# A change to a kernel

A Trainium2 kernel in raw Bass for eight cores. Each change is traced through the code before it is run; then its result is given, and at the end why.

## The inputs

From the reference program:

~~~python
kernel_name = 'mk_seq_postln_d1_jaxref_2048_ff2b0a'
def setup_inputs(seed: int = 0):
    np.random.seed(seed)
    _w = jnp.asarray
    def _L0_attn_setup():
        import jax, jax.numpy as jnp
        import numpy as np
        H = 16
        KVH = 4
        D = 128
        HID = 2048
        EPS = 1e-06
        GROUPS = H // KVH
        def elu_plus_one(x):
            return jax.nn.elu(x) + 1.0
        def _repeat_kv(x, b, s):
            x = x.reshape(b, s, KVH, 1, D)
            x = jnp.broadcast_to(x, (b, s, KVH, GROUPS, D))
            return x.reshape(b, s, H * D)
        def _split_heads(x, b, s, nh):
            return x.reshape(b, s, nh, D).transpose(0, 2, 1, 3)
        key = jax.random.key(seed)
        ks = jax.random.split(key, 8)
        s = 0.02
        return {'hidden_states': jax.random.normal(ks[0], (2, 4096, HID), jnp.float32), 'Wq': jax.random.normal(ks[1], (H * D, HID), jnp.float32) * s, 'bq': jnp.zeros((H * D,), jnp.float32), 'Wk': jax.random.normal(ks[2], (KVH * D, HID), jnp.float32) * s, 'bk': jnp.zeros((KVH * D,), jnp.float32), 'Wv': jax.random.normal(ks[3], (KVH * D, HID), jnp.float32) * s, 'bv': jnp.zeros((KVH * D,), jnp.float32), 'Wo': jax.random.normal(ks[4], (HID, H * D), jnp.float32) * s}
    _L0_attn_in = _L0_attn_setup()
    def _L0_ffn_setup():
        import jax, jax.numpy as jnp
        import numpy as np
        D_MODEL = 2048
        D_FF = 8192
        def absmean_quant(w):
            scale = jnp.mean(jnp.abs(w))
            mask = (jnp.abs(w) >= scale * 0.7).astype(w.dtype)
            return jnp.sign(w) * mask
        key = jax.random.key(seed)
        k_x, k_w1, k_w2 = jax.random.split(key, 3)
        x = jax.random.normal(k_x, (4, 4096, D_MODEL), dtype=jnp.float32)
        w1 = jax.random.normal(k_w1, (D_FF, D_MODEL), dtype=jnp.float32)
        b1 = jnp.zeros((D_FF,), dtype=jnp.float32)
        w2 = jax.random.normal(k_w2, (D_MODEL, D_FF), dtype=jnp.float32)
        b2 = jnp.zeros((D_MODEL,), dtype=jnp.float32)
        return {'x': x, 'w1': w1, 'b1': b1, 'w2': w2, 'b2': b2}
    _L0_ffn_in = _L0_ffn_setup()
    _d = {
        "L0_attn_hidden_states": _L0_attn_in["hidden_states"],
        "L0_attn_Wq": _L0_attn_in["Wq"],
        "L0_attn_bq": _L0_attn_in["bq"],
        "L0_attn_Wk": _L0_attn_in["Wk"],
        "L0_attn_bk": _L0_attn_in["bk"],
        "L0_attn_Wv": _L0_attn_in["Wv"],
        "L0_attn_bv": _L0_attn_in["bv"],
        "L0_attn_Wo": _L0_attn_in["Wo"],
        "L0_ffn_w1": _L0_ffn_in["w1"],
        "L0_ffn_b1": _L0_ffn_in["b1"],
        "L0_ffn_w2": _L0_ffn_in["w2"],
        "L0_ffn_b2": _L0_ffn_in["b2"],
    }
    _x0 = _d["L0_attn_hidden_states"]
    _d["L0_attn_hidden_states"] = jax.random.normal(jax.random.fold_in(jax.random.key(seed), 1), (4, 4096, 2048), dtype=_x0.dtype)
    del _x0
    return _d
~~~

## The kernel

This version passes the check below. Parts that the changes do not touch are left out, as marked.

~~~python
import contextlib
import numpy as np
import concourse.bass as bass
import concourse.mybir as mybir
from concourse.bass_utils import run_bass_kernel_spmd
F32 = mybir.dt.float32
BF16 = mybir.dt.bfloat16
# ... lines 8 to 13 stand in the diff
EPS_LN = 1e-5
CBAR = float(np.float32(0.7978845608))
K2048 = CBAR * 2048.0
C24 = float(2.0 ** -24)
# ... lines 18 to 20 left out
KB = 1024
# ... lines 22 to 60 left out
W1_PRE = 4
PRE_ITEM = [48, 52, 56, 60]
# ... lines 63 to 70 stand in the diff
    def din(name, shape):
        return nc.dram_tensor(name, shape, F32, kind="ExternalInput").ap()
# ... lines 73 to 85 left out
    out = nc.dram_tensor("out", [2048, 2048], F32, kind="ExternalOutput").ap()
    x1s = nc.dram_tensor("x1s", [16, 128, 2048], F32, kind="Internal").ap()
# ... lines 88 to 93 stand in the diff
    MA = nc.alloc_sbuf_tensor("MA", [128, 4096], F32)
    MB = nc.alloc_sbuf_tensor("MB", [128, 4096], F32)
    MC = nc.alloc_sbuf_tensor("MC", [128, 3072], F32)
    r1, r1f = R1.ap(), R1.bitcast(F32).ap()
    r3, r3f, r38 = R3.ap(), R3.bitcast(F32).ap(), R3.bitcast(FP8).ap()
    r18 = R1.bitcast(FP8).ap()
    rw, rwf, rw8 = RW.ap(), RW.bitcast(F32).ap(), RW.bitcast(FP8).ap()
    maf, mab = MA.ap(), MA.bitcast(BF16).ap()
    mbf, mbb, mb8 = MB.ap(), MB.bitcast(BF16).ap(), MB.bitcast(FP8).ap()
# ... lines 103 to 108 stand in the diff
    bq_sb = nc.alloc_sbuf_tensor("bq_sb", [128, 16], F32).ap()
    bq1_sb = nc.alloc_sbuf_tensor("bq1_sb", [128, 16], F32).ap()
    b1_sb = nc.alloc_sbuf_tensor("b1_sb", [128, 64], F32).ap()
    stats = nc.alloc_sbuf_tensor("stats", [128, 8 * 24], F32).ap()
    mv = nc.alloc_sbuf_tensor("mv", [128, 16], F32).ap()
    lnv = nc.alloc_sbuf_tensor("lnv", [128, 8], F32).ap()
    rstd = nc.alloc_sbuf_tensor("rstd", [128, 8], F32).ap()
    thr = nc.alloc_sbuf_tensor("thr", [128, 8], F32).ap()
# ... lines 117 to 122 stand in the diff
    def x_oth(blk, dc):
        return r3[:, blk * 8192 + dc * 512: blk * 8192 + (dc + 1) * 512]
    def x_own(t, dc):
        return r1[:, t * 8192 + dc * 512: t * 8192 + (dc + 1) * 512]
    def x_quarter(blk, q):
        base = r3 if blk < 4 else r1
# ... lines 129 to 134 left out
    def stage(j):
        return maf[:, j * 2048:(j + 1) * 2048] if j < 2 else mbf[:, 0:2048]
# ... lines 137 to 178 left out
    def wo_sb(ic, g):
        base, o = (rw, 0) if g < 2 else (r1, 0)
        o += ic * 1024 + (g % 2) * 512
        return base[:, o:o + 512]
    def wo_pair(half, pr):
        base, o = (rw, 0) if half == 0 else (r1, 0)
# ... lines 185 to 190 left out
    def w1q_sb(k):
        return mc8[:, (k % 4) * 2048:(k % 4 + 1) * 2048]
# ... lines 193 to 209 stand in the diff
    def b_raw(k, i):
        base, o = raw_at(k, i)
        return {"r3": r38, "mb": mb8, "r1": r18}[base][:, o:o + 2 * KB]
    def b_s1(k):
        return r38[:, (48 + 2 * k) * KB:(50 + 2 * k) * KB]
    def b_s6(k):
# ... lines 216 to 260 stand in the diff
        return zrow(tt)[:, g * 512:(g + 1) * 512]
    def st2(c, g):
# ... lines 263 to 281 left out
    def hb_half(P, half):
        base, o = (rw, 13312) if P == 0 else (r1, 30720)
# ... lines 284 to 290 left out
    def sems(name, n):
        return [sem(f"{name}{i}") for i in range(n)]
    d_bq, d_b1, d_bk, d_bv, d_b2 = [sem(n) for n in ("d_bq", "d_b1", "d_bk", "d_bv", "d_b2")]
    d_wk, d_wv, d_x0, d_xq = sems("d_wk", 4), sems("d_wv", 4), sems("d_x0_", 4), sems("d_xq", 4)
    d_x = sems("d_x", 8)
    d_st = sems("d_st", 3)
    d_h = sems("d_h", 3)
    d_wq = sems("d_wq", 3)
# ... lines 299 to 319 stand in the diff
    def n_m(u, i):
        return 7 * (u - NU_CL) + i
# ... lines 322 to 327 left out
    HF, H21, H12, H22 = range(1, 5)
    def n_h(u, i):
        return 4 * u + i
    def n_hs(j):
        return 16 * (j + 1)
# ... lines 333 to 345 left out
    def w_half(u):
        return w_tile(NW_FULL + u // 2)[:, (u % 2) * 1024:(u % 2 + 1) * 1024]
# ... lines 348 to 371 stand in the diff
    C_BASE = [sum(4 if m in CLASSICAL else 12 for m in range(n)) for n in range(NQ2 + 1)]
    T_BASE = [sum(n_prod(y // 4) for y in range(x)) for x in range(65)]
# ... lines 374 to 383 left out
    STRASSEN_X = [x for x in range(64) if x // 4 not in CLASSICAL]
    def n_as(x, i):
        return 4 * STRASSEN_X.index(x) + i
    def n_bz(n):
        return 4 * (n + 1)
# ... lines 389 to 406 stand in the diff
        e.dma_start(out=bvbc, in_=bv).then_inc(d_bv, 16)
        e.dma_start(out=bq_sb, in_=bq).then_inc(d_bq, 16)
# ... lines 409 to 411 left out
        def load_w(i):
            if W_PREV[i] >= 0:
                e.wait_ge(a_abs, W_PREV[i] + 1)
            e.dma_start(out=stage(w_slot(i)), in_=w_tile(i)).then_inc(d_st[w_slot(i)], 16)
# ... lines 416 to 445 left out
        def load_pre(r):
            if r == 0:
                e.wait_ge(a_abs, NW_ALL)
            elif r == 1:
                e.wait_ge(d_x1[2], 16 * 5)
            else:
                e.wait_ge(v_p2, r - 1)
# ... lines 453 to 493 stand in the diff
                    load_half(h + 3)
            if u == PRE_U0 - 1:
                load_pre(0)
                load_pre(1)
            if 1 <= u <= 59:
                load_w1(4 + u)
# ... lines 500 to 540 stand in the diff
            if q >= 1:
                e.dma_start(out=rw[:, q * 2048:(q + 1) * 2048], in_=wkh[q]).then_inc(d_wk[q], 16)
# ... lines 543 to 548 left out
        e.affine_select(ident, ident, pattern=[[-1, 128]], compare_op=ALU.is_equal, fill=0.0,
                        base=0, channel_multiplier=1).then_inc(p_id)
# ... lines 551 to 585 left out
        def sum_block(j, i):
            a11, a12 = w_half_block(2 * j, 0), w_half_block(2 * j, 1)
            a21, a22 = w_half_block(2 * j + 1, 0), w_half_block(2 * j + 1, 1)
            if i == Q5:
# ... lines 590 to 593 left out
                if j >= 4:
                    e.wait_ge(t_m, n_m(2 * (j - 2) + 1, M3))
                e.tensor_tensor(w_sum(j, 0), a11, a12, ALU.add, saturate=False).then_inc(p_q)
            else:
                if i == Q1:
                    if j < 3:
                        e.wait_ge(v_w1, 2 * j + 2)
                    else:
                        e.wait_ge(p_w1, n_w1(2 * j + 1))
                x, y, op, k = {Q1: (a11, a22, ALU.add, 1), Q6: (a21, a11, ALU.subtract, 2),
                               Q7: (a12, a22, ALU.subtract, 3), Q2: (a21, a22, ALU.add, 4)}[i]
# ... lines 605 to 619 stand in the diff
            j, P = u // 2, u % 2
            if j + 1 < 32:
                if j + 1 >= 3:
                    join_w1(2 * (j + 1) + P)
                for i in (Q5,) if P == 0 else (Q1, Q6, Q7, Q2):
                    sum_block(j + 1, i)
# ... lines 626 to 659 stand in the diff
            e.wait_ge(v_sv, sc + 1)
            for h in range(4):
# ... lines 662 to 854 left out
        def bank_free(n, i):
            m = P_BASE[n] + i
            if m >= 8:
                e.wait_ge(v_c, n_free(m - 8))
            elif m == 0:
                e.wait_ge(v_q, n_q(62, VC22))
            elif m == 1:
                e.wait_ge(a_c, n_c(63, C1))
                e.wait_ge(v_q, n_q(63, VF2))
            elif m == 2:
                e.wait_ge(a_c, n_c(63, C4))
            elif m == 3:
                e.wait_ge(a_c, n_c(63, C5))
            else:
# ... lines 869 to 889 stand in the diff
                for o in range(2):
                    i = 2 * tt + o
                    if s == 0:
                        bank_free(n, i)
                    for kk in range(2):
                        for fh in range(2):
                            for j in range(4):
                                b = kk * 2048 + fh * 1024 + j * 256 + tt * 128
                                ins = e.matmul(PB[z_bank(n, i)], a_raw(x)[:, b:b + 128],
                                               b_raw(2 * s + kk, 2 * o + fh)[:, j * 512:(j + 1) * 512],
                                               start=(s == 0 and kk + fh + j == 0),
                                               stop=(s == 3 and kk + fh + j == 5))
# ... lines 902 to 915 stand in the diff
                        e.wait_ge(v_as, n_as(x, a))
# ... lines 917 to 930 left out
                ins.then_inc(t_z)
# ... lines 932 to 937 left out
    def vector_program(e):
        e.wait_ge(d_wk[0], 16)
        e.tensor_copy(rw[:, 0:2048], stage(0)).then_inc(v_wk)
        e.wait_ge(v_wk, 1)
# ... lines 942 to 947 stand in the diff
        e.wait_ge(d_bk, 16)
# ... lines 949 to 955 stand in the diff
            e.wait_ge(t_k, sc + 1)
# ... lines 957 to 961 left out
        def make_sk(sc):
            e.wait_ge(v_kb, sc + 1)
            e.wait_ge(a_e, sc + 1)
# ... lines 965 to 1037 left out
        def ternary_w1(k):
# ... lines 1039 to 1044 left out
            e.wait_ge(v_b, k + 1)
            e.scalar_tensor_tensor(w1q_sb(k), stage(k % 2), thr[:, 1:2], b8t,
                                   ALU.is_ge, ALU.subtract, saturate=False).then_inc(v_w1)
        def mask_w1(k):
# ... lines 1049 to 1051 left out
            else:
                e.wait_ge(t_m, n_m(2 * (k // 2 - 2) + 1, M3))
            e.tensor_scalar(w1q_u(k), stage(k % 2), thr[:, 0:1], BITS_N, ALU.is_le, ALU.mult)
            if k == 6:
# ... lines 1056 to 1074 stand in the diff
            e.wait_ge(v_y, j + 1)
            e.bn_stats(st(c, g), yslot(c)[:, g * 512:(g + 1) * 512]).then_inc(v_bn)
            if j in ENDS:
                e.wait_ge(v_bn, j + 1)
                if c >= 2:
                    e.wait_ge(a_rs, c - 1)
                e.bn_aggr(mv[:, 2 * (c % 2):2 * (c % 2) + 2], st_all(c)).then_inc(v_ag)
        def finish_chunk(c):
            e.wait_ge(a_rs, c + 1)
            e.tensor_scalar(yslot(c), yslot(c), mv[:, 2 * (c % 2):2 * (c % 2) + 1],
                            rstd[:, c % 2:c % 2 + 1], ALU.subtract, ALU.mult).then_inc(v_x1)
# ... lines 1086 to 1133 left out
        for u in range(NU_CL, NU):
# ... lines 1135 to 1148 left out
            e.tensor_tensor(tq(u, 0), PB[m_bank(u, M6)], tq(u, 0), ALU.add).then_inc(v_q)
            e.wait_ge(t_m, n_m(u, M7))
            e.wait_ge(v_q, n_q(u, VF2))
            e.tensor_tensor(tq(u, 3), PB[m_bank(u, M7)], tq(u, 3), ALU.add).then_inc(v_q)
            e.wait_ge(t_m, n_m(u, M2))
            e.tensor_tensor(tq(u, 1), PB[m_bank(u, M2)], tq(u, 1), ALU.add).then_inc(v_q)
            e.wait_ge(v_q, n_q(u, VH1))
            e.tensor_tensor(tq(u, 0), tq(u, 0), PB[m_bank(u, M2)], ALU.subtract).then_inc(v_q)
            if u == THR2_QUAD - 1:
                begin_threshold(1)
            if 0 <= u - PRE_U0 < N_PRE:
# ... lines 1160 to 1170 stand in the diff
                            ALU.add).then_inc(v_as)
# ... lines 1172 to 1189 stand in the diff
            e.bn_stats(st2(c, g), cslot(n, tt, o)).then_inc(v_bz)
        def post_classical(n):
            e.wait_ge(d_zp, n_zp(n))
            for i in range(4):
                e.wait_ge(t_z, T_BASE[4 * n + 3] + i + 1)
                c = cslot(n, i // 2, i % 2)
                e.tensor_tensor(c, PB[z_bank(n, i)], c, ALU.add).then_inc(v_c)
                if i >= 1:
                    stats_of(n, (i - 1) // 2, (i - 1) % 2, i)
                if n >= 8 and i == 3:
                    aggregate(n, 0)
            stats_of(n, 1, 1, 4)
            if n >= 8:
                aggregate(n, 1)
# ... lines 1204 to 1247 left out
        def normalise_z(n, tt):
            t = 2 * (n - 8) + tt
            e.wait_ge(v_lt, t + 1)
            e.wait_ge(a_rs2, t + 1)
            for o, m in ((0, 2048),) if t < 15 else ((0, 1024), (1024, 1024)):
                z = zrow(tt)[:, o:o + m]
                e.tensor_scalar(z, z, mv[:, 2 * tt:2 * tt + 1], rstd[:, tt:tt + 1],
                                ALU.subtract, ALU.mult).then_inc(v_ln)
        e.wait_ge(v_q, n_q(NU - 1, VC22))
        for x in range(64):
            n = x // 4
            if x + 1 in STRASSEN_X:
                a_sums(x + 1)
# ... lines 1261 to 1297 stand in the diff
        def abs_tile(i):
            j = w_slot(i)
            e.wait_ge(d_st[j], N_W[i])
            e.activation(stage(j), stage(j), AF.Abs, accum_out=wsum[:, i:i + 1]).then_inc(a_abs)
        def abs_half(u):
            e.wait_ge(d_h[u % 3], 16 * (u // 3 + 1))
            i = NW_FULL + u
            e.activation(stage_half(u), stage_half(u), AF.Abs, accum_out=wsum[:, i:i + 1]).then_inc(a_abs)
        e.wait_ge(v_init, 6)
# ... lines 1307 to 1336 left out
        def chunk_rstd(c):
# ... lines 1338 to 1342 left out
            e.activation(lnv[:, c % 2:c % 2 + 1], mv[:, 2 * (c % 2) + 1:2 * (c % 2) + 2], AF.Ln,
                         bias=c_eps_ln).then_inc(a_ls)
            e.wait_ge(a_ls, c + 1)
            e.activation(rstd[:, c % 2:c % 2 + 1], lnv[:, c % 2:c % 2 + 1], AF.Exp,
                         scale=-0.5).then_inc(a_rs)
# ... lines 1348 to 1367 left out
        def gelu(u, half, par, src):
# ... lines 1369 to 1373 left out
            e.activation(hb(P, half, par), src.rearrange("p (qd t) -> p qd t", qd=2), AF.Gelu,
                         bias=b1_sb[:, 2 * j + par:2 * j + par + 1]).then_inc(a_h)
# ... lines 1376 to 1385 left out
                abs_half(h)
        def neg_w2(r):
# ... lines 1388 to 1402 stand in the diff
                e.wait_ge(a_h, n_h(u - 2, H22))
            e.activation(tq(u, slot), PB[m_bank(u, i)], AF.Copy).then_inc(a_c)
        for u in range(NU_CL, NU):
            halves = list(w_behind_u(u))
            if u > NU_CL:
                e.wait_ge(v_q, n_q(u - 1, VC12))
# ... lines 1409 to 1430 left out
        e.wait_ge(v_q, n_q(NU - 1, VC12))
        gelu(NU - 1, 1, 0, tq(NU - 1, 2))
        e.wait_ge(v_q, n_q(NU - 1, VC22))
        gelu(NU - 1, 1, 1, tq(NU - 1, 0))
        store_hid(NU - 1, 1)
        def prefill(n):
            p, t = n // 8, n % 8
            if n == 0:
# ... lines 1439 to 1451 stand in the diff
                c = 2 * t + tt
                e.dma_start(out=zrow(tt)[:, p * 1024:(p + 1) * 1024],
                            in_=x1s[c, :, p * 1024:(p + 1) * 1024]).then_inc(d_zp, 16)
                if p == 1:
                    e.dma_start(out=zrow(tt)[:, 0:1024], in_=zs[c, :, 0:1024]).then_inc(d_zp, 16)
        def store_z(n):
            e.wait_ge(v_c, C_BASE[n + 1])
            for tt in range(2):
                e.dma_start(out=zs[2 * n + tt, :, 0:1024], in_=zrow(tt)[:, 0:1024]).then_inc(d_zs, 16)
        def rstd_z(t):
            tt = t % 2
            e.wait_ge(v_lt, t + 1)
            if t >= 2:
                e.wait_ge(v_ln, t - 1)
            else:
                e.wait_ge(v_x1, NCH)
            e.activation(lnv[:, tt:tt + 1], mv[:, 2 * tt + 1:2 * tt + 2], AF.Ln, bias=c_eps_ln).then_inc(a_ls2)
            e.wait_ge(a_ls2, t + 1)
            e.activation(rstd[:, tt:tt + 1], lnv[:, tt:tt + 1], AF.Exp, scale=-0.5).then_inc(a_rs2)
        def store_out(t):
            for o, m in ((0, 2048),) if t < 15 else ((0, 1024), (1024, 1024)):
# ... lines 1473 to 1486 stand in the diff
            rstd_z(2 * (n - 8) + 1)
            store_out(2 * (n - 8))
# ... lines 1489 to 1500 left out
def kernel(L0_attn_hidden_states, L0_attn_Wq, L0_attn_bq, L0_attn_Wk,
# ... lines 1502 to 1514 left out
    w2_h = contig(f32(L0_ffn_w2).T.reshape(16, 4, 128, 4, 512).transpose(3, 0, 2, 1, 4)
# ... lines 1516 to 1541 left out
~~~

## The check

Each version is built for the chip and then run in the instruction-level simulator with its race detector on. The run must end, and the outputs must be finite and agree with the reference within bounds. A version can fail by a data race, a semaphore race, a deadlock, NaN or inf, wrong values, a read of memory that it has not written, or a refusal by the build. The simulator fills memory that was never written with NaN and refuses most reads of bytes that still belong to an earlier tile.

## Change 1, to the kernel above

~~~diff
--- before.py
+++ after.py
@@ -8,6 +8,7 @@
 FP8 = mybir.dt.float8e4
 U8 = mybir.dt.uint8
 I32 = mybir.dt.int32
+U16 = mybir.dt.uint16
 AF = mybir.ActivationFunctionType
 ALU = mybir.AluOpType
 EPS_ATTN = 1e-6
@@ -63,8 +64,11 @@
 N_PRE = 26
 PRE_U0 = 38
 NQ2 = 16
-CLASSICAL = (0, 1, 8)
+CLASSICAL = (0, 1)
+X_CODE = 6
 BITS_P, BITS_N = 56.0, 184.0
+STEP = 16.0
+OFFSET = float(0x2020)
 def build_nc():
     nc = bass.Bass("TRN2", target_bir_lowering=False)
     es = contextlib.ExitStack()
@@ -88,6 +92,7 @@
     hd = nc.dram_tensor("hd", [8, 128, 64 * 256], BF16, kind="Internal").ap()
     zs = nc.dram_tensor("zs", [16, 128, 2048], F32, kind="Internal").ap()
     w2qd = nc.dram_tensor("w2qd", [64, 128, 2048], FP8, kind="Internal").ap()
+    w2sd = nc.dram_tensor("w2sd", [24, 128, 2048], FP8, kind="Internal").ap()
     R1 = nc.alloc_sbuf_tensor("R1", [128, 32768], BF16)
     R3 = nc.alloc_sbuf_tensor("R3", [128, 32768], BF16)
     RW = nc.alloc_sbuf_tensor("RW", [128, 16384], BF16)
@@ -103,6 +108,7 @@
     mcf, mcb, mc8 = MC.ap(), MC.bitcast(BF16).ap(), MC.bitcast(FP8).ap()
     r1u, r3u, rwu, mbu, mcu = [t.bitcast(U8).ap() for t in (R1, R3, RW, MB, MC)]
     r1i, r3i, rwi, mbi, mci = [t.bitcast(I32).ap() for t in (R1, R3, RW, MB, MC)]
+    r1h, mch = R1.bitcast(U16).ap(), MC.bitcast(U16).ap()
     ident = nc.alloc_sbuf_tensor("ident", [128, 128], BF16).ap()
     kvsb = nc.alloc_sbuf_tensor("kvsb", [128, 512], BF16).ap()
     ksrep = nc.alloc_sbuf_tensor("ksrep", [128, 512], BF16).ap()
@@ -117,6 +123,7 @@
     c_none = nc.alloc_sbuf_tensor("c_none", [128, 1], F32).ap()
     c_eps_at = nc.alloc_sbuf_tensor("c_eps_at", [128, 1], F32).ap()
     c_eps_ln = nc.alloc_sbuf_tensor("c_eps_ln", [128, 1], F32).ap()
+    c_pair = nc.alloc_sbuf_tensor("c_pair", [128, 1], F32).ap()
     PBt = [nc.alloc_psum_tensor(f"PB{i}", [128, 512], F32) for i in range(8)]
     PB = [t.ap() for t in PBt]
     PBb = [t.bitcast(BF16).ap() for t in PBt]
@@ -193,17 +200,15 @@
     def w2_tile(r):
         pair, k, i = r // 32, (r % 32) // 4, r % 4
         return w2h[2 * pair + i // 2, 2 * k + i % 2]
-    def pm_u(i):
-        return mbu[:, 8 * KB:10 * KB] if i % 2 == 0 else mcu[:, 8 * KB:10 * KB]
-    def pm_i(i):
-        return mbi[:, 2 * KB:2 * KB + 512] if i % 2 == 0 else mci[:, 2 * KB:2 * KB + 512]
+    pm1_u, pm1_i = mbu[:, 8 * KB:10 * KB], mbi[:, 2 * KB:2 * KB + 512]
+    pm2_u, pm2_i = mcu[:, 8 * KB:10 * KB], mci[:, 2 * KB:2 * KB + 512]
     def w1q_u(k):
         return mcu[:, (k % 4) * 2048:(k % 4 + 1) * 2048]
     def w1q_i(k):
         return mci[:, (k % 4) * 512:(k % 4 + 1) * 512]
     def raw_at(k, i):
         if k == 0:
-            return ("mb", (10 + 2 * i) * KB) if i < 3 else ("r1", 58 * KB)
+            return "mb", (8 + 2 * i) * KB
         if k == 2:
             return "mb", 2 * i * KB
         return "r3", (0, 16, 0, 24, 32, 40, 0, 8)[k] * KB + 2 * i * KB
@@ -216,45 +221,51 @@
         return rw8[:, 2 * k * KB:2 * (k + 1) * KB]
     def b_s7(k):
         return rw8[:, (16 + 2 * k) * KB:(18 + 2 * k) * KB]
-    def w2_ma(r):
-        return r - N_PRE if r < 28 else r - 27
     def w2_stage(r):
-        if r < N_PRE or r == 28:
-            return mbf[:, 0:2048] if r % 2 == 0 and r != 28 else r1f[:, 12288:14336]
-        j = w2_ma(r) % 2
-        return maf[:, j * 2048:(j + 1) * 2048]
-    def w2_dst_u(r):
         if r < N_PRE:
-            return rwu[:, 30 * KB:32 * KB] if r % 2 == 0 else r1u[:, 56 * KB:58 * KB]
+            return mbf[:, 0:2048] if r % 2 == 0 else r1f[:, 12288:14336]
+        return maf[:, (r % 2) * 2048:(r % 2 + 1) * 2048]
+    def w2_at(r):
+        if r < N_PRE:
+            return ("rw", 30 * KB) if r % 2 == 0 else ("r1", 56 * KB)
         if r < 32:
-            o = raw_at((r % 32) // 4, r % 4)[1]
-            return r3u[:, o:o + 2 * KB]
-        return mcu[:, (r % 4) * 2 * KB:(r % 4 + 1) * 2 * KB]
-    def w2_dst_i(r):
-        if r < N_PRE:
-            return rwi[:, 7680:8192] if r % 2 == 0 else r1i[:, 14336:14848]
-        if r < 32:
-            o = raw_at((r % 32) // 4, r % 4)[1] // 4
-            return r3i[:, o:o + 512]
-        return mci[:, (r % 4) * 512:(r % 4 + 1) * 512]
-    def w2_dst_8(r):
-        if r < N_PRE:
-            return rw8[:, 30 * KB:32 * KB] if r % 2 == 0 else r18[:, 56 * KB:58 * KB]
-        return mc8[:, (r % 4) * 2 * KB:(r % 4 + 1) * 2 * KB]
-    def a_slot(x):
-        return r1[:, (x % 3) * 7168:(x % 3 + 1) * 7168]
+            return "r3", raw_at(r // 4, r % 4)[1]
+        k, i = r // 4, r % 4
+        if k % 2 == 1:
+            return "mc", 2 * i * KB
+        return "r1", (48, 50, 56, 58)[i] * KB
+    def w2_u(r):
+        base, o = w2_at(r)
+        return {"rw": rwu, "r1": r1u, "r3": r3u, "mc": mcu}[base][:, o:o + 2 * KB]
+    def w2_i(r):
+        base, o = w2_at(r)
+        return {"rw": rwi, "r1": r1i, "r3": r3i, "mc": mci}[base][:, o // 4:o // 4 + 512]
+    def w2_8(r):
+        base, o = w2_at(r)
+        return {"rw": rw8, "r1": r18, "r3": r38, "mc": mc8}[base][:, o:o + 2 * KB]
+    def w2_h(r):
+        base, o = w2_at(r)
+        return {"r1": r1h, "mc": mch}[base][:, o // 2:o // 2 + 1024]
+    def dsum_u(j):
+        return r1u[:, (60 + 2 * j) * KB:(62 + 2 * j) * KB]
+    def dsum_i(j):
+        return r1i[:, (15 + j // 2) * KB + (j % 2) * 512:(15 + j // 2) * KB + (j % 2) * 512 + 512]
+    def dsum_8(j):
+        return r18[:, (60 + 2 * j) * KB:(62 + 2 * j) * KB]
     def a_raw(x):
-        return a_slot(x)[:, 0:4096]
+        return r1[:, (x % 4) * 4096:(x % 4 + 1) * 4096]
     def a_view(x):
         return a_raw(x).rearrange("p (kk fh j t) -> p kk fh j t", kk=2, fh=2, j=4)
     def a_part(x, fh, tt):
         return a_view(x)[:, :, fh, :, tt * 128:(tt + 1) * 128]
     def a_25(x):
-        return a_slot(x)[:, 4096:6144]
+        o = 16384 + (x % 2) * 3072
+        return r1[:, o:o + 2048]
     def a_1(x):
-        return a_slot(x)[:, 6144:7168]
+        o = 18432 + (x % 2) * 3072
+        return r1[:, o:o + 1024]
     def zrow(tt):
-        o = 10752 + tt * 2048
+        o = 11264 + tt * 2048
         return r1f[:, o:o + 2048]
     def cslot(n, tt, o):
         g = 2 * (n // 8) + o
@@ -299,21 +310,22 @@
     d_wo = sems("d_wo", 2)
     d_yi, d_y, d_x1 = sems("d_yi", 3), sems("d_y", 3), sems("d_x1_", 3)
     d_hs = sems("d_hs", 4)
-    d_ha = sems("d_ha", 3)
-    d_w2f, d_t2 = sems("d_w2f", 4), sems("d_t2_", 4)
-    d_br = sems("d_br", 4)
+    d_ha = sems("d_ha", 4)
+    d_w2f, d_t2 = sems("d_w2f", 4), sems("d_t2_", 2)
+    d_cs, d_ds = sems("d_cs", 8), sems("d_ds", 2)
+    d_br, d_bs = sems("d_br", 4), sems("d_bs", 4)
     d_zp, d_zs, d_out = sem("d_zp"), sem("d_zs"), sem("d_out")
     t_k, t_v, t_kv, t_q, t_n, t_qk, t_wo, t_tr, t_thr, t_cl, t_m, t_z = [
         sem(n) for n in ("t_k", "t_v", "t_kv", "t_q", "t_n", "t_qk", "t_wo", "t_tr", "t_thr",
                          "t_cl", "t_m", "t_z")]
     (v_init, v_kb, v_sk, v_sv, v_kvev, v_m, v_sq, v_at, v_y, v_bn, v_ag, v_x1, v_xb, v_thr,
-     v_b, v_w1, v_p2, v_c, v_bz, v_ln, v_lt, v_bs, v_q, v_wk, v_as, v_s) = [
+     v_b, v_w1, v_p2, v_c, v_bz, v_ln, v_lt, v_bs, v_q, v_wk, v_as, v_s, v_d) = [
         sem(n) for n in ("v_init", "v_kb", "v_sk", "v_sv", "v_kvev", "v_m", "v_sq", "v_at", "v_y",
                          "v_bn", "v_ag", "v_x1", "v_xb", "v_thr", "v_b", "v_w1", "v_p2", "v_c",
-                         "v_bz", "v_ln", "v_lt", "v_bs", "v_q", "v_wk", "v_as", "v_s")]
-    a_e, a_abs, a_eq, a_l, a_r, a_x1T, a_ls, a_rs, a_h, a_c, a_ls2, a_rs2, a_n1, a_n2 = [
+                         "v_bz", "v_ln", "v_lt", "v_bs", "v_q", "v_wk", "v_as", "v_s", "v_d")]
+    a_e, a_abs, a_eq, a_l, a_r, a_x1T, a_ls, a_rs, a_h, a_c, a_ls2, a_rs2, a_n1, a_n2, a_cv = [
         sem(n) for n in ("a_e", "a_abs", "a_eq", "a_l", "a_r", "a_x1T", "a_ls", "a_rs", "a_h",
-                         "a_c", "a_ls2", "a_rs2", "a_n1", "a_n2")]
+                         "a_c", "a_ls2", "a_rs2", "a_n1", "a_n2", "a_cv")]
     p_id, p_b2, p_bs, p_q, p_w1, p_w2, p_s = [
         sem(n) for n in ("p_id", "p_b2", "p_bs", "p_q", "p_w1", "p_w2", "p_s")]
     M1, M4, M5, M6, M7, M2, M3 = range(1, 8)
@@ -348,24 +360,13 @@
     def w1_load_no(k):
         return 16 * (N_ST[k % 2] + k // 2 + 1)
     def w2_signal(r):
-        if r == 28:
-            return d_w2f[1]
-        return d_w2f[r % 2] if r < N_PRE else d_w2f[2 + w2_ma(r) % 2]
+        return d_w2f[r % 2] if r < N_PRE else d_w2f[2 + r % 2]
     def w2_load_no(r):
-        if r == 28:
-            return 16 * (N_PRE // 2 + 1)
-        return 16 * ((r if r < N_PRE else w2_ma(r)) // 2 + 1)
+        return 16 * ((r if r < N_PRE else r - N_PRE) // 2 + 1)
     def n_w1(k):
         return k - 5
-    def n_n2(r):
-        return r + 1 if r < N_PRE else r - 31 + N_PRE
-    def t2_signal(r):
-        return d_t2[r % 2] if r < N_PRE else d_t2[r % 4]
     def n_t2(r):
-        if r < N_PRE:
-            return 16 * (r // 2 + 1)
-        return 16 * ((N_PRE // 2 if r % 4 < 2 else 0) + (r - 32) // 4 + 1)
-    T2_LAST = [n_t2(60 + j) for j in range(4)]
+        return 16 * (r // 2 + 1)
     def n_prod(n):
         return 4 if n in CLASSICAL else 7
     P_BASE = [sum(n_prod(m) for m in range(n)) for n in range(NQ2 + 1)]
@@ -389,18 +390,36 @@
     def n_zp(n):
         return 32 * (n + 1) if n < 8 else 256 + 64 * (n - 7)
     def n_br(pair, s):
-        return (48, 32, 16, 16)[s] * (pair + 1)
-    def n_s1(pair, k):
-        return 24 * pair + k + 1
-    def n_s34(pair, k, i):
-        return 24 * pair + 8 + 2 * k + i
-    def n_ps(pair, k, i):
-        return 16 * pair + 2 * k + i
+        return (48, 32, 16, 16)[s] + pair * (32, 32, 16, 16)[s]
+    def n_s1(k):
+        return 3 * k + 1
+    def n_s6(k):
+        return 3 * k + 2
+    def n_s7(k):
+        return 3 * k + 3
+    def n_s3(k):
+        return 24 + 2 * k + 1
+    def n_s4(k):
+        return 24 + 2 * k + 2
+    D6, D7, D1 = 1, 2, 3
+    def n_d(k, i):
+        return 3 * k + i
+    def n_d3(k):
+        return 2 * k + 1
+    def n_d4(k):
+        return 2 * k + 2
+    V6, V7, V3, V4, V1, V0R, V3R = range(1, 8)
+    def n_cv(k, i):
+        return 7 * k + i
+    def cs_signal(k, i):
+        return d_cs[(k % 2) * 4 + i]
+    def n_cs(k):
+        return 16 * (k // 2 + 1)
+    def step(x):
+        return divmod(x - X_CODE, 3)
     def p_tiles(x):
-        if not 8 <= x < 29 or x % 4 == 3:
-            return range(0)
-        a = 32 + 6 * (x // 4 - 2) + 2 * (x % 4)
-        return range(a, min(a + 2, 64))
+        k, ph = step(x)
+        return range(32 + 4 * k + 2 * ph, 34 + 4 * k + 2 * ph) if 0 <= k < 8 and ph < 2 else range(0)
     def sync_program(e):
         e.dma_start(out=stage(0), in_=wkh[0]).then_inc(d_wk[0], 16)
         e.dma_start(out=bk1bc, in_=bk).then_inc(d_bk, 16)
@@ -453,41 +472,53 @@
                 e.wait_ge(a_n2, r - 1)
             e.dma_start(out=w2_stage(r), in_=w2_tile(r)).then_inc(w2_signal(r), 16)
         def load_w2(r):
-            if r < 28:
+            if r < N_PRE + 2:
                 e.wait_ge(v_w1, 63 + r - N_PRE)
-            elif r == 28:
-                e.wait_ge(v_p2, N_PRE)
-                e.wait_ge(a_n2, N_PRE)
-            else:
-                e.wait_ge(v_p2, r - 2 if r < 31 else r - 1)
-                if r >= 34:
-                    e.wait_ge(a_n2, n_n2(r - 2))
+            else:
+                e.wait_ge(v_p2, r - 1)
+                e.wait_ge(a_n1, r - 1)
             e.dma_start(out=w2_stage(r), in_=w2_tile(r)).then_inc(w2_signal(r), 16)
         def load_raw(pair, a, b):
-            if pair == 0:
-                for j in range(2):
-                    e.wait_ge(d_t2[j], n_t2(b - 2 + j) if (b - 2) % 2 == j else n_t2(b - 1))
-            else:
-                for r in range(max(32, b - 4), b):
-                    e.wait_ge(t2_signal(r), n_t2(r))
             k, i = (a % 32) // 4, a % 4
             base, o = raw_at(k, i)
             n = (b - a) * 2 * KB
-            e.dma_start(out={"r3": r38, "mb": mb8, "r1": r18}[base][:, o:o + n].rearrange("p (r f) -> p r f", f=2048),
+            e.dma_start(out={"r3": r38, "mb": mb8}[base][:, o:o + n].rearrange("p (r f) -> p r f", f=2048),
                         in_=w2qd[a:b].rearrange("r p f -> p r f")).then_inc(d_br[(a % 32) // 8], 16)
+        def spilled(b):
+            for j in range(2):
+                e.wait_ge(d_t2[j], n_t2(b - 2 + j) if (b - 2) % 2 == j else n_t2(b - 1))
+        def load_sum(q, base, o, no):
+            a = 8 * no + 2 * q
+            e.dma_start(out=base[:, o:o + 4 * KB].rearrange("p (r f) -> p r f", f=2048),
+                        in_=w2sd[a:a + 2].rearrange("r p f -> p r f")).then_inc(d_bs[q], 16)
+        def load_group(q):
+            for k in (2 * q, 2 * q + 1):
+                for i in range(4):
+                    e.wait_ge(cs_signal(k, i), n_cs(k))
+            a = 32 + 8 * q
+            if q < 2:
+                load_raw(1, a, a + 4)
+                load_raw(1, a + 4, a + 8)
+            else:
+                load_raw(1, a, a + 8)
+            e.wait_ge(d_ds[0], 16 * (4 * q + 4))
+            e.wait_ge(d_ds[1], 16 * (2 * q + 2))
+            load_sum(q, r38, (48 + 4 * q) * KB, 0)
+            load_sum(q, rw8, (16 + 4 * q) * KB, 2)
+            load_sum(q, rw8, 4 * q * KB, 1)
         def load_a(x):
             n = x // 4
             if n < 4:
                 e.wait_ge(d_hs[n // 2], n_hs(8 * (x % 4) + 7))
             elif x % 4 == 0:
                 e.wait_ge(d_hs[(n % 8) // 2], n_hs(31))
-            if x < 2:
+            if x < 3:
                 e.wait_ge(t_m, n_m(62, M3))
-            elif x == 2:
+            elif x == 3:
                 e.wait_ge(t_m, n_m(63, M3))
             else:
-                e.wait_ge(t_z, T_BASE[x - 2])
-            e.dma_start(out=a_raw(x), in_=hd[n % 8, :, (x % 4) * 4096:(x % 4 + 1) * 4096]).then_inc(d_ha[x % 3], 16)
+                e.wait_ge(t_z, T_BASE[x - 3])
+            e.dma_start(out=a_raw(x), in_=hd[n % 8, :, (x % 4) * 4096:(x % 4 + 1) * 4096]).then_inc(d_ha[x % 4], 16)
         for u in range(NU):
             for h in w_behind_u(u - 1) if u >= 1 else ():
                 if h + 3 < NW_HALF:
@@ -500,41 +531,36 @@
             if 2 <= u + 2 - PRE_U0 < N_PRE:
                 load_pre(u + 2 - PRE_U0)
             if u == 50:
-                load_raw(0, 0, 3)
-                load_raw(0, 3, 4)
+                spilled(4)
+                load_raw(0, 1, 4)
             if u >= 62:
                 load_w2(N_PRE + u - 62)
         load_a(0)
+        e.wait_ge(p_w1, n_w1(63))
+        load_raw(0, 0, 1)
+        spilled(8)
         load_raw(0, 4, 8)
         load_a(1)
+        load_a(2)
+        load_w2(28)
         e.wait_ge(v_p2, N_PRE - 1)
-        e.wait_ge(a_n2, N_PRE - 1)
+        e.wait_ge(a_n1, N_PRE - 1)
         load_raw(0, 8, 12)
         load_raw(0, 12, 16)
+        e.wait_ge(t_m, n_m(63, M3))
+        load_raw(0, 16, 24)
+        load_w2(29)
+        load_a(3)
+        spilled(N_PRE)
         load_raw(0, 24, 26)
-        load_w2(28)
-        load_w2(29)
         load_w2(30)
-        load_a(2)
-        load_raw(0, 16, 24)
         load_w2(31)
-        load_a(3)
         for x in range(4, 64):
             load_a(x)
-            for r in p_tiles(x - 1):
+            for r in p_tiles(x):
                 load_w2(r)
-            if 30 <= x < 34:
-                q = x - 30
-                e.wait_ge(t_z, T_BASE[29 + q])
-                if q == 0:
-                    load_raw(1, 32, 35)
-                    load_raw(1, 35, 36)
-                    load_raw(1, 36, 40)
-                elif q == 1:
-                    load_raw(1, 40, 44)
-                    load_raw(1, 44, 48)
-                else:
-                    load_raw(1, 32 + 8 * q, 40 + 8 * q)
+            if 32 <= x < 36:
+                load_group(x - 32)
         e.wait_ge(d_out, 16 * 17)
     def gpsimd_program(e):
         for q in range(4):
@@ -605,15 +631,14 @@
                 e.tensor_tensor(w_sum(j, k), x, y, op, saturate=False).then_inc(p_q)
         def join_w1(k):
             e.wait_ge(v_w1, k + 1)
-            e.tensor_tensor(w1q_i(k), w1q_i(k), pm_i(0), ALU.add).then_inc(p_w1)
+            e.tensor_tensor(w1q_i(k), w1q_i(k), pm1_i, ALU.add).then_inc(p_w1)
         def join_w2(r):
             e.wait_ge(v_p2, r + 1)
-            if r < N_PRE or r >= 32:
-                e.wait_ge(a_n2, n_n2(r))
-            e.tensor_tensor(w2_dst_i(r), w2_dst_i(r), pm_i(1 if r < N_PRE else r), ALU.add).then_inc(p_w2)
+            e.wait_ge(a_n2, r + 1)
+            e.tensor_tensor(w2_i(r), w2_i(r), pm2_i, ALU.add).then_inc(p_w2)
         def store_w2(r):
             e.wait_ge(p_w2, r + 1)
-            e.dma_start(out=w2qd[r], in_=w2_dst_8(r)).then_inc(t2_signal(r), 16)
+            e.dma_start(out=w2qd[r], in_=w2_8(r)).then_inc(d_t2[r % 2], 16)
         for i in (Q5, Q1, Q6, Q7, Q2):
             sum_block(2, i)
         for u in range(NU_CL, NU):
@@ -626,34 +651,49 @@
             if 0 <= u - PRE_U0 < N_PRE:
                 join_w2(u - PRE_U0)
                 store_w2(u - PRE_U0)
-            if u == 63:
-                join_w2(26)
-                join_w2(27)
-        def sum_w2(pair, k):
-            if k % 2 == 0:
-                e.wait_ge(d_br[k // 2], n_br(pair, k // 2))
-            if k >= 6 and pair == 0:
-                e.wait_ge(p_w2, 4 * k + 4)
-            e.tensor_tensor(b_s6(k), b_raw(k, 0), b_raw(k, 2), ALU.add, saturate=False).then_inc(p_s)
-            if pair == 0 and k < 2:
-                join_w2(28 + 2 * k)
-            e.tensor_tensor(b_s7(k), b_raw(k, 1), b_raw(k, 3), ALU.add, saturate=False).then_inc(p_s)
-            if pair == 0 and k < 2:
-                join_w2(29 + 2 * k)
-        e.wait_ge(t_m, n_m(63, M3))
-        e.wait_ge(a_h, n_h(63, H22))
-        for h in range(2):
-            e.wait_ge(d_hs[h], n_hs(31))
-        for j in range(2):
-            e.wait_ge(d_t2[j], n_t2(N_PRE - 2 + j))
-        for k in range(8):
-            sum_w2(0, k)
-        for x in range(8, 29):
+        for r in range(N_PRE, 32):
+            join_w2(r)
+        def code_sum(k, i, a, b):
+            j = 1 if i == D7 else 0
+            r0 = 32 + 4 * k
+            if i == D1:
+                e.wait_ge(d_ds[0], 16 * (2 * k + 1))
+            elif i == D6:
+                e.wait_ge(p_w2, r0 + 4)
+                if k == 0:
+                    e.wait_ge(d_hs[2], n_hs(31))
+                    e.wait_ge(d_hs[3], n_hs(31))
+                else:
+                    e.wait_ge(d_ds[0], 16 * 2 * k)
+            elif k >= 1:
+                e.wait_ge(d_ds[1], 16 * k)
+            e.tensor_tensor(dsum_i(j), w2_i(r0 + a), w2_i(r0 + b), ALU.add).then_inc(p_s)
+        def store_sum(k, i, no):
+            e.wait_ge(a_cv, n_cv(k, i))
+            j = 1 if i == V7 else 0
+            e.dma_start(out=w2sd[8 * no + k], in_=dsum_8(j)).then_inc(d_ds[j], 16)
+        def store_block(k, i, cv):
+            e.wait_ge(a_cv, n_cv(k, cv))
+            r = 32 + 4 * k + i
+            e.dma_start(out=w2qd[r], in_=w2_8(r)).then_inc(cs_signal(k, i), 16)
+        for x in range(X_CODE, X_CODE + 27):
+            k, ph = step(x)
             for r in p_tiles(x):
                 join_w2(r)
-                store_w2(r)
-        for k in range(8):
-            sum_w2(1, k)
+            if ph == 0 and k >= 1:
+                store_sum(k - 1, V6, 1)
+                store_sum(k - 1, V7, 2)
+            if ph == 1 and k >= 1:
+                store_block(k - 1, 2, V3)
+                store_block(k - 1, 1, V4)
+                code_sum(k - 1, D1, 0, 3)
+            if ph == 2 and k >= 1:
+                store_sum(k - 1, V1, 0)
+                store_block(k - 1, 0, V0R)
+                store_block(k - 1, 3, V3R)
+            if ph == 2 and k < 8:
+                code_sum(k, D6, 0, 2)
+                code_sum(k, D7, 1, 3)
     def tensor_program(e):
         def kv_products(sc):
             e.wait_ge(v_sk, sc + 1)
@@ -869,21 +909,17 @@
                 e.wait_ge(v_q, n_q(63, (VH1, VF, VH2, VC22)[m - 4]))
         def b_ready(n, s, i):
             k = 2 * s + 1
-            pair = n // 8
-            if i < 2:
-                e.wait_ge(v_s, n_s34(pair, k, 2 - i))
-            elif i == 3:
-                e.wait_ge(v_s, n_s1(pair, k))
-            elif i == 4:
-                e.wait_ge(p_s, n_ps(pair, k, 2))
-            elif i == 6:
-                e.wait_ge(p_s, n_ps(pair, k, 1))
+            if n == 2 and i in (0, 1, 3, 4, 6):
+                e.wait_ge(v_s, {0: n_s4, 1: n_s3, 3: n_s1, 4: n_s7, 6: n_s6}[i](k))
+            if n == 8 and i == 0:
+                e.wait_ge(d_br[s], n_br(1, s))
+            if n == 8 and i == 3:
+                e.wait_ge(d_bs[s], 48)
         def classical(n, s):
             x = 4 * n + s
-            e.wait_ge(d_ha[x % 3], 16 * (x // 3 + 1))
-            pair = n // 8
-            if n in (0, 8):
-                e.wait_ge(d_br[s], n_br(pair, s))
+            e.wait_ge(d_ha[x % 4], 16 * (x // 4 + 1))
+            if n == 0:
+                e.wait_ge(d_br[s], n_br(0, s))
             if n == 0 and s == 3:
                 e.wait_ge(p_w2, 32)
             for tt in range(2):
@@ -902,14 +938,12 @@
                     ins.then_inc(t_z)
         def strassen(n, s):
             x = 4 * n + s
-            fresh = n in (2, 9)
             for i in range(7):
                 if s == 0:
                     bank_free(n, i)
-                if fresh:
-                    b_ready(n, s, i)
+                b_ready(n, s, i)
                 if i == 0:
-                    e.wait_ge(d_ha[x % 3], 16 * (x // 3 + 1))
+                    e.wait_ge(d_ha[x % 4], 16 * (x // 4 + 1))
                 else:
                     a = (0, 0, 1, 2, 4, 0, 0)[i]
                     if a:
@@ -942,6 +976,7 @@
         e.memset(c_none, -1.0).then_inc(v_init)
         e.memset(c_eps_at, EPS_ATTN).then_inc(v_init)
         e.memset(c_eps_ln, EPS_LN).then_inc(v_init)
+        e.memset(c_pair, -2.0).then_inc(v_init)
         e.memset(ones, 1.0).then_inc(v_init)
         for sc in (0, 1, 2, 3, 8, 9):
             e.memset(sv_sb(sc), 1.0).then_inc(v_init)
@@ -949,7 +984,7 @@
         e.tensor_scalar(bk1bc, bk1bc, 1.0, None, ALU.add).then_inc(v_init)
         e.wait_ge(d_bq, 16)
         e.tensor_scalar(bq1_sb, bq_sb, 1.0, None, ALU.add).then_inc(v_init)
-        e.wait_ge(v_init, 12)
+        e.wait_ge(v_init, 13)
         e.wait_ge(d_bv, 16)
         bv3 = bvbc.rearrange("p (h e) -> p h e", h=4)
         def add_bk(sc, bank):
@@ -1056,19 +1091,12 @@
                 e.wait_ge(v_w1, 6)
             else:
                 e.wait_ge(p_w1, n_w1(k - 1))
-            e.tensor_scalar(pm_u(0), stage(k % 2), thr[:, 1:2], BITS_P, ALU.is_ge, ALU.mult).then_inc(v_w1)
+            e.tensor_scalar(pm1_u, stage(k % 2), thr[:, 1:2], BITS_P, ALU.is_ge, ALU.mult).then_inc(v_w1)
         def mask_w2(r):
             e.wait_ge(w2_signal(r), w2_load_no(r))
-            if N_PRE <= r < 32:
-                e.wait_ge(t_m, n_m(62, M3))
-                e.tensor_scalar(w2_dst_u(r), w2_stage(r), thr[:, 2:3], BITS_N, ALU.is_le, ALU.mult)
-            if r == N_PRE:
-                e.wait_ge(p_w1, n_w1(63))
-            elif r > N_PRE + 1:
-                e.wait_ge(p_w2, r - 1)
-            elif r >= 1:
-                e.wait_ge(p_w2, min(r, N_PRE))
-            e.tensor_scalar(pm_u(1 if r < N_PRE else r), w2_stage(r), thr[:, 3:4], BITS_P,
+            if r >= 1:
+                e.wait_ge(p_w2, r)
+            e.tensor_scalar(pm2_u, w2_stage(r), thr[:, 3:4], BITS_P if r < 32 else STEP,
                             ALU.is_ge, ALU.mult).then_inc(v_p2)
         def bn_item(j):
             c, g = ITEMS[j]
@@ -1160,11 +1188,15 @@
                 mask_w2(u - PRE_U0)
             if u == 63:
                 mask_w2(26)
-                mask_w2(27)
         sum_m3(NU - 1)
+        mask_w2(27)
         def a_sums(x):
-            e.wait_ge(d_ha[x % 3], 16 * (x // 3 + 1))
+            e.wait_ge(d_ha[x % 4], 16 * (x // 4 + 1))
             v = a_view(x)
+            if x - 2 in STRASSEN_X:
+                e.wait_ge(t_z, T_BASE[x - 1])
+            elif x == STRASSEN_X[0]:
+                e.wait_ge(t_m, n_m(63, M3))
             e.tensor_tensor(a_25(x).rearrange("p (kk j t) -> p kk j t", kk=2, j=4), v[:, :, 0], v[:, :, 1],
                             ALU.add).then_inc(v_as)
             e.tensor_tensor(a_1(x).rearrange("p (kk j t) -> p kk j t", kk=2, j=4), a_part(x, 0, 0), a_part(x, 1, 1),
@@ -1172,18 +1204,35 @@
             e.wait_ge(v_as, n_as(x, 2))
             e.tensor_tensor(a_part(x, 0, 1), a_part(x, 0, 1), a_part(x, 0, 0), ALU.subtract).then_inc(v_as)
             e.tensor_tensor(a_part(x, 1, 0), a_part(x, 1, 0), a_part(x, 1, 1), ALU.subtract).then_inc(v_as)
-        def sum_s1(pair, k):
+        def sum_raw(k):
             if k % 2 == 0:
-                e.wait_ge(d_br[k // 2], n_br(pair, k // 2))
-            if k >= 6 and pair == 0:
+                e.wait_ge(d_br[k // 2], n_br(0, k // 2))
+            if k >= 6:
                 e.wait_ge(p_w2, 4 * k + 4)
+            if k == 0:
+                e.wait_ge(t_m, n_m(63, M3))
             e.tensor_tensor(b_s1(k), b_raw(k, 0), b_raw(k, 3), ALU.add, saturate=False).then_inc(v_s)
-        def sum_s34(pair, k):
+            if k == 0:
+                e.wait_ge(a_h, n_h(63, H22))
+                for h in range(2):
+                    e.wait_ge(d_hs[h], n_hs(31))
+            if k == 7:
+                e.wait_ge(d_t2[0], n_t2(N_PRE - 2))
+            e.tensor_tensor(b_s6(k), b_raw(k, 0), b_raw(k, 2), ALU.add, saturate=False).then_inc(v_s)
+            e.tensor_tensor(b_s7(k), b_raw(k, 1), b_raw(k, 3), ALU.add, saturate=False).then_inc(v_s)
+        def sum_in_place(k):
             if k % 2 == 0:
-                e.wait_ge(t_z, T_BASE[(5 if pair == 0 else 33) + k // 2])
-            e.wait_ge(p_s, n_ps(pair, k, 2))
+                e.wait_ge(t_z, T_BASE[5 + k // 2])
+            e.wait_ge(v_s, n_s7(7))
             e.tensor_tensor(b_raw(k, 2), b_raw(k, 2), b_raw(k, 3), ALU.subtract, saturate=False).then_inc(v_s)
             e.tensor_tensor(b_raw(k, 1), b_raw(k, 1), b_raw(k, 0), ALU.subtract, saturate=False).then_inc(v_s)
+        def code_differences(k):
+            r0 = 32 + 4 * k
+            e.wait_ge(p_s, n_d(k, D7))
+            e.scalar_tensor_tensor(w2_h(r0 + 2), w2_h(r0 + 2), OFFSET, w2_h(r0 + 3),
+                                   ALU.add, ALU.subtract).then_inc(v_d)
+            e.scalar_tensor_tensor(w2_h(r0 + 1), w2_h(r0 + 1), OFFSET, w2_h(r0),
+                                   ALU.add, ALU.subtract).then_inc(v_d)
         def stats_of(n, tt, o, done):
             c, g = 2 * (n % 8) + tt, 2 * (n // 8) + o
             e.wait_ge(v_c, n_c2(n, done))
@@ -1261,37 +1310,33 @@
             if x % 4 == 0 and n >= 9:
                 normalise_z(n - 1, 0)
                 normalise_z(n - 1, 1)
-            if x < 2:
-                for r in range(28 + 2 * x, 30 + 2 * x):
+            for k, a, b in ((0, 28, 30), (1, 30, 31), (2, 31, 32)) if x == 0 else ():
+                sum_raw(k)
+                for r in range(a, b):
                     mask_w2(r)
+            if 1 <= x < 3:
+                sum_raw(2 * x + 1)
+                if x == 1:
+                    sum_raw(4)
             if x == 3:
                 post_classical(0)
-            if 2 <= x < 6:
-                sum_s1(0, 2 * (x - 2))
-                sum_s1(0, 2 * (x - 2) + 1)
-            if 5 <= x < 7:
-                sum_s34(0, 2 * (x - 5))
-                sum_s34(0, 2 * (x - 5) + 1)
+                sum_raw(6)
+            if x == 4:
+                sum_raw(7)
+            if 5 <= x < 8:
+                sum_in_place(2 * (x - 5))
+                sum_in_place(2 * (x - 5) + 1)
             if x == 7:
                 post_classical(1)
-            if 7 <= x < 9:
-                sum_s34(0, 2 * (x - 5))
-                sum_s34(0, 2 * (x - 5) + 1)
+                sum_in_place(6)
+                sum_in_place(7)
             for r in p_tiles(x):
                 mask_w2(r)
-            if x >= 8 and x % 4 == 3 and n != 8:
+            k, ph = step(x)
+            if ph == 0 and 1 <= k <= 8:
+                code_differences(k - 1)
+            if x >= 8 and x % 4 == 3:
                 post_strassen(n)
-            if 29 <= x < 33:
-                sum_s1(1, 2 * (x - 29))
-                sum_s1(1, 2 * (x - 29) + 1)
-            if 33 <= x < 35:
-                sum_s34(1, 2 * (x - 33))
-                sum_s34(1, 2 * (x - 33) + 1)
-            if x == 35:
-                post_classical(8)
-            if 35 <= x < 37:
-                sum_s34(1, 2 * (x - 33))
-                sum_s34(1, 2 * (x - 33) + 1)
         normalise_z(15, 0)
         normalise_z(15, 1)
     def scalar_program(e):
@@ -1388,15 +1433,58 @@
             e.wait_ge(w2_signal(r), w2_load_no(r))
             if r == 0:
                 e.wait_ge(v_thr, N_THR[2])
-            if r < N_PRE:
-                if r >= 2:
-                    e.wait_ge(t2_signal(r), n_t2(r - 2))
-            elif r >= 36:
-                e.wait_ge(t2_signal(r), n_t2(r - 4))
-            e.activation(w2_dst_8(r), w2_stage(r), AF.Sign, bias=thr[:, 5:6], scale=-1.0,
+            if 2 <= r < N_PRE:
+                e.wait_ge(d_t2[r % 2], n_t2(r - 2))
+            if r == N_PRE:
+                e.wait_ge(t_m, n_m(62, M3))
+            e.activation(w2_8(r), w2_stage(r), AF.Sign, bias=thr[:, 5:6], scale=-1.0,
                          saturate=False).then_inc(a_n1)
-            e.wait_ge(a_n1, n_n2(r))
-            e.activation(w2_dst_u(r), w2_dst_8(r), AF.Relu, scale=BITS_N).then_inc(a_n2)
+            e.wait_ge(a_n1, r + 1)
+            e.activation(w2_u(r), w2_8(r), AF.Relu, scale=BITS_N).then_inc(a_n2)
+        def code_w2(r):
+            k, i = (r - 32) // 4, r % 4
+            e.wait_ge(w2_signal(r), w2_load_no(r))
+            if k >= 2:
+                e.wait_ge(cs_signal(k, i), n_cs(k - 2))
+            elif r == 32:
+                e.wait_ge(t_m, n_m(63, M3))
+                e.wait_ge(v_p2, 32)
+                e.wait_ge(d_t2[1], n_t2(N_PRE - 1))
+            e.activation(w2_8(r), w2_stage(r), AF.Sign, bias=thr[:, 3:4], saturate=False).then_inc(a_n1)
+            e.wait_ge(a_n1, r + 1)
+            e.activation(w2_u(r), w2_8(r), AF.Relu, scale=STEP).then_inc(a_n2)
+        def value_of_sum(k, i):
+            j = 1 if i == V7 else 0
+            e.wait_ge(p_s, n_d(k, {V6: D6, V7: D7, V1: D1}[i]))
+            e.activation(dsum_8(j), dsum_u(j), AF.Identity, bias=c_pair, scale=1.0 / STEP,
+                         saturate=False).then_inc(a_cv)
+        def value_of_difference(k, i):
+            r = 32 + 4 * k + i
+            e.wait_ge(v_d, n_d3(k) if i == 2 else n_d4(k))
+            e.activation(w2_8(r), w2_u(r), AF.Identity, bias=c_pair, scale=1.0 / STEP,
+                         saturate=False).then_inc(a_cv)
+        def value_of_block(k, i):
+            r = 32 + 4 * k + i
+            e.wait_ge(p_s, n_d(k, D1))
+            e.wait_ge(v_d, n_d4(k))
+            e.activation(w2_8(r), w2_u(r), AF.Identity, bias=c_none, scale=1.0 / STEP,
+                         saturate=False).then_inc(a_cv)
+        def codes(x):
+            k, ph = step(x)
+            for r in p_tiles(x):
+                code_w2(r)
+            if not 1 <= k <= 8:
+                return
+            if ph == 0:
+                value_of_sum(k - 1, V6)
+                value_of_sum(k - 1, V7)
+            elif ph == 1:
+                value_of_difference(k - 1, 2)
+                value_of_difference(k - 1, 1)
+            else:
+                value_of_sum(k - 1, V1)
+                value_of_block(k - 1, 0)
+                value_of_block(k - 1, 3)
         def copy_product(u, i, k, slot):
             e.wait_ge(t_m, n_m(u, i))
             if u >= NU_CL + 2:
@@ -1439,13 +1527,14 @@
                 for j in range(3):
                     e.wait_ge(d_x1[j], 16 * (6 if j == 0 else 5))
                 e.wait_ge(t_m, n_m(63, M3))
-                e.wait_ge(v_p2, 29)
-                e.wait_ge(a_n2, N_PRE)
-                for j in range(2):
-                    e.wait_ge(d_t2[j], n_t2(N_PRE - 2 + j))
+                e.wait_ge(v_p2, N_PRE)
+                e.wait_ge(a_n1, N_PRE)
             elif n <= 8:
                 e.wait_ge(d_zs, 32 * n)
                 e.wait_ge(v_bz, n_bz(n - 1))
+                if n == 8:
+                    for i in range(4):
+                        e.wait_ge(cs_signal(6, i), n_cs(6))
             else:
                 e.wait_ge(d_out, 32 * (n - 8))
             for tt in range(2):
@@ -1473,14 +1562,14 @@
                 e.wait_ge(v_ln, t + 1 + o // 1024)
                 e.dma_start(out=out[t * 128:(t + 1) * 128, o:o + m],
                             in_=zrow(t % 2)[:, o:o + m]).then_inc(d_out, 16)
+        for r in range(N_PRE, 32):
+            neg_w2(r)
         prefill(0)
         for n in range(8):
             for x in range(4 * n + 1, 4 * n + 4):
-                for r in p_tiles(x):
-                    neg_w2(r)
+                codes(x)
             store_z(n)
-            for r in p_tiles(4 * n + 4):
-                neg_w2(r)
+            codes(4 * n + 4)
             prefill(n + 1)
         for n in range(8, 16):
             rstd_z(2 * (n - 8))
~~~

### Trace

1. Hunks in order.
- Constants: `U16`, `CLASSICAL = (0, 1)`, `X_CODE`, `STEP`, `OFFSET`.
- Memory: DRAM `w2sd`, views `r1h`/`mch`, the 4-byte `c_pair`.
- Layouts: one `pm1`, one `pm2`; raw k=0 in MB 8-16 KB; `w2_at`; `dsum` at R1 60-64 KB; four `a_raw` slots, two `a_25`/`a_1` slots; `zrow` moves.
- Semaphores and count functions: `d_ha` 4, `d_t2` 2, new `d_cs`, `d_ds`, `d_bs`, `v_d`, `a_cv`.
- Sync: load order, `spilled`, `load_group`.
- Gpsimd: joins, `code_sum`, `store_sum`, `store_block`.
- Tensor: `b_ready`, `d_ha` index.
- Vector: one more init, masks, `sum_raw`, `sum_in_place`, `code_differences`.
- Scalar: `code_w2`, `value_of_*`, `prefill` waits.

2. R1 in bytes. `a_raw` 0-32 KB. `a_25`/`a_1` pairs at 32-38 and 38-44 KB. `zrow(0)` 44-52, `zrow(1)` 52-60. Even-k codes are at 48, 50, 56, 58 KB, inside the second halves of both zrows. Is that a conflict? For n<8, `prefill` and `store_z` touch columns 0:1024 only, 44-48 and 52-56 KB. At n=8 the second halves are written, behind `e.wait_ge(cs_signal(6, i), n_cs(6))`; k=6 is the last even k. Odd k lives in MC 0-8 KB, pm2 at MC 8-10 KB. Closed by that wait.

3. Old tenants of R1. Stage of odd r<26 is 48-56 KB: `prefill(0)` waits `v_p2` 26 and `a_n1` 26, so both readers of r=25 are done. The odd spill at 56-58 KB: `code_w2(32)` waits `d_t2[1]` at `n_t2(25)` = 208, r=25's store. The hidden-half buffer at 60 KB: D6 of k=0 waits `d_hs[2]` and `d_hs[3]` at `n_hs(31)` before writing dsum. D7 and D1 follow on the same program.

4. MB block 0 now overlaps pm1 (8-10 KB). `load_raw(0, 0, 1)` follows `e.wait_ge(p_w1, n_w1(63))`, the last join reading pm1. k=2 in MB 0-8 KB is loaded after `v_p2` 25 and `a_n1` 25, covering r=24, the last even user of that stage.

5. Loads of the spilled first half lost some `d_t2` waits. `load_raw(0, 16, 24)` reads r=23 from DRAM; who orders its store? `load_w2(28)` comes earlier on sync and waits `a_n1` 27, so neg 25's Sign has run; neg 25 waited `d_t2[1]` at `n_t2(23)`. r=22 comes through neg 24. r=24 and 25 use `spilled(N_PRE)`, 208 on both. The DMA page of the Trainium skill says only the full increment shows that data has landed; each wait is a full multiple. `d_br[0]` gets (1,4), (0,1), (4,8) = 48; then 32, 16, 16, matching `n_br`; pair 1 adds 32, 32, 16, 16.

6. Start of the tail: is there a cycle? mask 27 waits join 26, which needs neg 26. neg 26 follows the last gelus on scalar, which need `v_q` VC22; `sum_m3(NU - 1)` precedes mask 27. Sync reaches `load_w2(28)` needing masks and Signs through 26. Vector at x=0 runs sum_raw(0), masks 28, 29, sum_raw(1), 30, sum_raw(2), 31. Load 29 needs Sign and mask 27, load 30 those of 28, load 31 those of 29. No wait points forward.

7. Sums of the first half. The `v_s` sequence is 3k+1..3k+3: k 0,1,2 at x=0, 3 and 4 at x=1, 5 at x=2, 6 at x=3, 7 at x=4, then in place from 25. RW 30-32 KB is guarded at k=7 by `d_t2[0]`; the hidden buffer in RW by `d_hs[0..1]`. `sum_in_place(6)` waits `T_BASE[8]`, the last classical reader; n=2 waits `n_s4(7)` = 40 at s=3.

8. Arithmetic of the codes. Sign(x+t) then Relu by 16 gives 16 above -t and 0 at or below; the mask adds 16 for x>=t. Codes are 0, 16, 32; x=-t becomes -1 as the reference wants. Sums per byte are at most 64, so the int32 add has no carry and is exact on GpSimd. The difference is (a + 0x2020) - b: in each byte 32+a-b lies in 0..64, so the uint16 result is borrow-free, below 2^24 and exact in fp32. All operands are SBUF at partition 0. Identity with scale 1/16 and bias -2 gives the pair values, bias -1 the block values.

9. In-place orders at k=0. Gpsimd x=8 makes D6, D7 (p_s 1, 2). Vector x=9 waits `n_d(0, D7)` = 2, then overwrites blocks 2 and 1. Scalar x=9 converts V6, V7; x=10 V3, V4; x=11 V1, V0R, V3R, the order of `n_cv`. D1 waits `d_ds[0]` 16 (V6 stored) and reads blocks 0 and 3, still codes; `value_of_block` waits D1 and `n_d4`. For k=4, D6 waits `d_ds[0]` 128 = eight stores, D7 `d_ds[1]` 64. `code_w2` at k=4 waits `n_cs(2)` = 32. Last, k=7 ends at x=32: gpsimd's range reaches 32 and scalar's `codes(32)` stands after `store_z(7)`.

10. Loop progress. Sync issues `load_a(x)` before the tiles of x. At x=10 load 38 needs mask and Sign of 36, done at x=9, whose `a_sums(10)` has its load. Scalar's `codes(4n + 4)` waits through `store_z(n)` for vector x=4n+3. `a_sums(x+1)` waits `T_BASE[x]`, products through x-1, needing earlier sums, loads and frees. Slot reuse `T_BASE[x - 3]` releases x-4.

11. `load_group(q)`. `load_a(32+q)` has waited `T_BASE[29+q]`, products through x=28+q: exactly n=7's reader of k=2q, 2q+1. All eight block stores, `d_ds[0]` 16(4q+4) and `d_ds[1]` 16(2q+2) are awaited. Order numbers 0, 1, 2 go to s1, s6, s7 addresses. n=8 waits `n_br(1, s)` at i=0 and 48 on `d_bs[s]` at i=3, before the sum products. q=3 depends on `codes(32)`, which needs no load after 35.

12. Init: 13 increments are c_none, two eps, c_pair, ones, six sv, bk1bc, bq1_sb. Scalar's `e.wait_ge(v_init, 6)` still covers all four bias constants; c_pair is fourth. The left-out scalar lines do not show whether a sixth item mattered. New semaphores add about fifteen, to roughly 145 in all, of the 256 on the core, of which some are reserved.

13. The riskiest new accesses are the codes inside `zrow` and the loss of per-load spill waits. The first closes at `prefill(8)`'s `cs_signal(6, i)` wait, the second at the `a_n1` 27 wait of `load_w2(28)`. No fault ranks above them; remaining doubt lies in left-out bank and statistics lines. The forecast is a pass.

Verdict before the run: it passes the check (chance of passing: 80 in 100).

### Result

The version passed the check.

## Why change 1 passed

A near version deadlocked:

~~~text
DeadlockException: Deadlock detected!
simulate(): machine quiescent with 5 timeline(s) still parked — deadlock:
  Core 0: ACT waits for DVE, DVE waits for PL, PL waits for ACT.
  Core 0: ACT is stuck at I-8584 (EventSemaphore, just before kernel.py:1419): v_q (Sem218) is 478 and must be >= 479. DVE I-4732 (TensorTensor, kernel.py:1159) would add 1, but comes 3 instructions after I-4729, where DVE is stuck; 1 more instruction would add to it.
[cut]
~~~

From that version to this one:

~~~diff
--- before.py
+++ after.py
@@ -1189,6 +1189,6 @@
             if u == 63:
                 mask_w2(26)
-                mask_w2(27)
         sum_m3(NU - 1)
+        mask_w2(27)
         def a_sums(x):
             e.wait_ge(d_ha[x % 4], 16 * (x // 4 + 1))
~~~

The easiest place to break is the end of the quad loop, where three engines hand work round. `mask_w2(27)` now waits `e.wait_ge(p_w2, r)`, that is 27, because one `pm2` buffer serves every tile. Count 27 is join 26, which waits `a_n2` at 27, so ACT must have run `neg_w2(26)`. ACT reaches that only after the last gelus, which wait for `v_q` at `n_q(NU - 1, VC12)` and `n_q(NU - 1, VC22)`. The increments ACT awaits come on DVE after the quad loop, from `sum_m3(NU - 1)`: nothing else stands between the two places of `mask_w2(27)` in the diff above.

This version puts `sum_m3(NU - 1)` ahead of `mask_w2(27)`, so ACT can go on. The near version kept `mask_w2(27)` under `if u == 63:`. Its message shows the resulting ring: ACT at `v_q` 478 of 479, DVE waiting for PL, PL waiting for ACT, and the missing increment three instructions behind DVE's own stop. The printed part of the message names the DVE stop only as I-4729, without its line or semaphore, but moving mask 27 alone removed the deadlock, and its `p_w2` wait is the one that depends on PL.

The kernel before the change had the same order safely: `min(r, N_PRE)` made mask 27 wait for 26 only, with alternating `pm_u`, and `join_w2` skipped `a_n2` for tiles 26 to 31.

The rule comes from the code and the message: a wait must not depend on an increment queued behind it on its own engine.

On a chip. No chip run of this version is shown, and a pass in the simulator leaves that open.

The trace in hindsight. The forecast was right. Step 6 decided it: it follows mask 27 to join 26, neg 26 and the last gelus, and closes on `sum_m3(NU - 1)` preceding mask 27, the one order that the near version lacked. Step 13 names the codes inside `zrow` and the spill waits as the riskiest places and not this order; both of those also recount correctly. Step 12 leaves the scalar lines after `v_init` open, step 13 the bank and statistics lines, and step 8 rests on `thr` contents that are not printed. The passing run settles these for the simulator only.

To carry over. When a change adds a third engine to a producer chain and merges two alternating buffers into one, recount each wait at the loop's last trip and check that no engine waits on a chain whose release stands later in its own program.
